# A change to a kernel

A Trainium2 kernel in Tile for eight cores. Each change is traced through the code before it is run; then its result is given, and at the end why.

## The inputs

From the reference program:

~~~python
kernel_name = 'mk_flamingo_gated_d1_seqx_r2_031799'
~~~

The reference program's inputs, by name, type and shape, before any split over the cores:

~~~text
x: bfloat16 [4, 1024, 512]
ctx_1024: bfloat16 [4, 1024, 512]
g_xattn: bfloat16 [1]
g_ffn: bfloat16 [1]
L0_xattn_Wq: bfloat16 [512, 512]
L0_xattn_bq: bfloat16 [512]
L0_xattn_Wk: bfloat16 [512, 512]
L0_xattn_bk: bfloat16 [512]
L0_xattn_Wv: bfloat16 [512, 512]
L0_xattn_bv: bfloat16 [512]
L0_xattn_Wo: bfloat16 [512, 512]
L0_xattn_bo: bfloat16 [512]
L0_ffn_router_w: bfloat16 [16, 512]
L0_ffn_router_b: bfloat16 [16]
L0_ffn_w1: bfloat16 [16, 512, 2048]
L0_ffn_b1: bfloat16 [16, 2048]
L0_ffn_w2: bfloat16 [16, 2048, 512]
L0_ffn_b2: bfloat16 [16, 512]
~~~

## The kernel

This version passes the check below. Lines that stand in the diff are not repeated here, as marked.

~~~python
# ... lines 1 to 4 stand in the diff
F32 = mybir.dt.float32
BF16 = mybir.dt.bfloat16
I32 = mybir.dt.int32
U32 = mybir.dt.uint32
ALU = mybir.AluOpType
ACT = mybir.ActivationFunctionType
AX = mybir.AxisListType
GROUPS = [list(range(8))]
P = 128
D = 512
NT = 4096
TPC = 512
TT = 4
E = 16
CAP = 640
SA = 256
SB = CAP - SA
DFF = 2048
FC = DFF // P
SC = 32.0 ** -0.5
def input_shard_spec():
    return {
        "L0_ffn_w1": (("core_a", "core_b", "hbm"), None, None),
        "L0_ffn_b1": (("core_a", "core_b", "hbm"), None),
        "L0_ffn_w2": (("core_a", "core_b", "hbm"), None, None),
        "L0_ffn_b2": (("core_a", "core_b", "hbm"), None),
    }
CW = 128 * 3 + 16 * 2 + 4 + 6
def const_tables():
    c = np.zeros((128, CW), np.float32)
    c[:, 0:128] = np.eye(128)
    c[:, 128:256] = np.arange(128)[None, :]
    c[:, 256:384] = np.triu(np.ones((128, 128)), 1)
    e = np.arange(16)
    c[:, 384:400] = ((e % 2) * 2048 + (e // 2) * 256)[None, :]
    c[:, 400:416] = (4096 + (e % 2) * 3072 + (e // 2) * 128)[None, :]
    for r in range(8):
        for h in range(4):
            c[r * 4 + h, 416 + h] = 1.0
        for h in range(6):
            c[r * 6 + h, 420 + h] = 1.0
    tok = np.zeros((8 * 128, TT), np.float32)
    for r in range(8):
        for t in range(TT):
            tok[r * 128:(r + 1) * 128, t] = (t // 2) * 2048 + r * 256 + (t % 2) * 128 + np.arange(128)
    msk = np.zeros((8 * 8, 128), np.float32)
    for r in range(8):
        msk[r * 8: r * 8 + r] = 1.0
    return c, tok, msk
def kernel(tc, ins, outs):
    nc = tc.nc
    full = lambda h: h[tuple(slice(None) for _ in h.shape)]
    ins = {k: full(v) for k, v in ins.items()}
    out = full(outs[0])
    x_d = ins["x"].rearrange("b s d -> (b s) d")
    ctx_d = ins["ctx_1024"].rearrange("b s d -> (b s) d")
    out_d = out.rearrange("b s d -> (b s) d")
    pid = nc.partition_id()
    with tc.manual_schedule():
        fast_body(tc, nc, ins, x_d, ctx_d, out_d, pid)
# ... lines 65 to 70 stand in the diff
    with (
        tc.tile_pool(name="cst", bufs=1) as cst,
# ... lines 73 to 97 stand in the diff
            for c in range(4):
                nc.sync.dma_start_transpose(out=WT[n][:, c, :], in_=ins["L0_xattn_" + n][:, c * P:(c + 1) * P])
        brows = cst.tile([40, P], BF16, name="brows")
        G_.dma_start(out=brows[0:4, :], in_=ins["L0_xattn_bq"].rearrange("(a p) -> a p", p=P))
        G_.dma_start(out=brows[4:8, :], in_=ins["L0_xattn_bk"].rearrange("(a p) -> a p", p=P))
        G_.dma_start(out=brows[8:40, :], in_=ins["L0_ffn_b1"].rearrange("e (a p) -> (e a) p", p=P))
        gg = cst.tile([P, 2], BF16, name="gg")
        G_.dma_start(out=gg[:, 0:1], in_=ins["g_xattn"].unsqueeze(0).to_broadcast([P, 1]))
        G_.dma_start(out=gg[:, 1:2], in_=ins["g_ffn"].unsqueeze(0).to_broadcast([P, 1]))
        bvb = cst.tile([P, D], BF16, name="bvb")
        G_.dma_start(out=bvb[:], in_=ins["L0_xattn_bv"].unsqueeze(0).to_broadcast([P, D]))
        bob = cst.tile([P, D], BF16, name="bob")
        rbb = cst.tile([P, E], BF16, name="rbb")
        rw = cst.tile([E, D], BF16, name="rw")
        b2b = cst.tile([P, 2, D], BF16, name="b2b")
        tokf = cst.tile([P, TT], F32, name="tokf")
# ... lines 114 to 121 stand in the diff
        V_.memset(ones[:], 1.0)
        ones_f = cst.tile([P, 1], F32, name="ones_f")
        V_.memset(ones_f[:], 1.0)
        eb = cst.tile([P, 2], F32, name="eb")
# ... lines 126 to 138 stand in the diff
        xnT = st1.tile([P, 4, TPC], BF16, name="xnT")
        xr = act.tile([P, TT, D], F32, name="xr")
        QT = st1.tile([P, 4, TPC], BF16, name="QT")
        KT = st1.tile([P, 4, 1024], BF16, name="KT")
        V = st1.tile([P, 8, D], BF16, name="V")
        AT = act.tile([P, 4, TPC], BF16, name="AT")
        def ln1_stats(h):
            mv = wrk.tile([P, 2, 2], F32, name="mv")
            for i in range(2):
                st = wrk.tile([P, 6], F32, name="bnst", bufs=4)
                V_.bn_stats(out=st[:], in_=x_sb[:, 2 * h + i, :])
                V_.bn_aggr(out=mv[:, i, :], in_=st[:])
            ve = wrk.tile([P, 2], F32, name="ve")
            V_.tensor_scalar(out=ve[:], in0=mv[:, :, 1], scalar1=1e-5, scalar2=None, op0=ALU.add)
            rs = wrk.tile([P, 2], F32, name="rs")
            G_.tensor_tensor(out=rs[:], in0=ve[:], in1=mhalf[:], op=ALU.pow)
            return mv, rs
        def ln1_apply(h, mv, rs, i):
            t = 2 * h + i
            xn = wrk.tile([P, D], BF16, name="xn")
            V_.tensor_scalar(out=xn[:], in0=x_sb[:, t, :], scalar1=mv[:, i, 0:1], scalar2=rs[:, i:i + 1], op0=ALU.subtract, op1=ALU.mult)
            return xn
# ... lines 161 to 167 stand in the diff
            for c in range(4):
                T_.matmul(ps[:], lhsT=WT["Wk"][:, c, g * P:(g + 1) * P], rhs=ctxT[:, c, h * 512:(h + 1) * 512], start=(c == 0), stop=(c == 3))
            V_.tensor_scalar(out=KT[:, g, h * 512:(h + 1) * 512], in0=ps[:], scalar1=bcol[:, 4 + g:5 + g], scalar2=None, op0=ALU.add)
        def q_proj(g, h):
            ps = misc([P, 256], F32)
            for c in range(4):
                T_.matmul(ps[:], lhsT=WT["Wq"][:, c, g * P:(g + 1) * P], rhs=xnT[:, c, h * 256:(h + 1) * 256], start=(c == 0), stop=(c == 3))
            V_.tensor_scalar(out=QT[:, g, h * 256:(h + 1) * 256], in0=ps[:], scalar1=bcol[:, g:g + 1], scalar2=None, op0=ALU.add)
        def v_proj(kt, b):
            ps = misc([P, 256], F32)
            for c in range(4):
                T_.matmul(ps[:], lhsT=ctxT[:, c, kt * P:(kt + 1) * P], rhs=WT["Wv"][:, c, b * 256:(b + 1) * 256], start=(c == 0), stop=(c == 3))
            V_.tensor_tensor(out=V[:, kt, b * 256:(b + 1) * 256], in0=ps[:], in1=bvb[:, b * 256:(b + 1) * 256], op=ALU.add)
        scopy = lambda out, in_: S_.activation(out=out, in_=in_, func=ACT.Copy)
        vcopy = lambda out, in_: V_.tensor_copy(out=out, in_=in_)
# ... lines 183 to 189 stand in the diff
        bps = misc([P, 40], BF16)
        T_.transpose(bps[:], brows[:], ident[0:40, 0:40])
        V_.tensor_copy(out=bcol[:], in_=bps[:])
        q_proj(0, 0)
        k_proj(0, 0)
        k_proj(0, 1)
        G_.dma_start(out=bob[:], in_=ins["L0_xattn_bo"].unsqueeze(0).to_broadcast([P, D]))
        G_.dma_start(out=rbb[:], in_=ins["L0_ffn_router_b"].unsqueeze(0).to_broadcast([P, E]))
        G_.dma_start(out=rw[:], in_=ins["L0_ffn_router_w"])
        G_.dma_start(out=b2b[:], in_=ins["L0_ffn_b2"].unsqueeze(0).to_broadcast([P, 2, D]))
        G_.dma_start(out=tokf[:], in_=tok_d[bass.ds(pid * 128, 128), :])
        G_.dma_start(out=mskf[:], in_=msk_d[bass.ds(pid * 8, 8), :])
        for e in range(2):
            for c in range(4):
                nc.sync.dma_start(out=w1s[:, e, c, :], in_=ins["L0_ffn_w1"][e, c * P:(c + 1) * P, :])
        for e in range(2):
            for c in range(4):
                nc.sync.dma_start(out=w2s[:, e, 4 * c:4 * c + 4, :], in_=ins["L0_ffn_w2"][e, c * 512:(c + 1) * 512, :].rearrange("(f p) d -> p f d", p=P))
        pts = {}
# ... lines 209 to 217 stand in the diff
                    for i in range(2):
                        b = 32 * (2 * j + i)
                        T_.matmul(sp[j][:, i, k, :], lhsT=KT[b:b + 32, g, kt * P:(kt + 1) * P], rhs=QT[b:b + 32, g, h * 256:(h + 1) * 256],
                                  start=(k == 0), stop=True, skip_group_check=(k == 1))
            pts[u] = []
            for j in range(2):
                pt = wrk.tile([P, 2, 2, 256], BF16, name="pt", bufs=6)
                S_.activation(out=pt[:], in_=sp[j][:], func=ACT.Exp, scale=SC)
                pts[u].append(pt)
        def avsm(u):
            h, g, kp = unit(u)
            if kp == 0:
                acc[0] = psA.tile([P, 2, 256], F32, name="acc")
            a = acc[0]
            pt = pts.pop(u)
            for k in range(2):
                kt = 2 * kp + k
                for hd in range(4):
                    T_.matmul(a[32 * hd:32 * hd + 32, 0, :], lhsT=V[:, kt, (4 * g + hd) * 32:(4 * g + hd) * 32 + 32], rhs=pt[hd // 2][:, hd % 2, k, :],
                              start=(kt == 0), stop=(kt == 7), skip_group_check=True)
                for hd in range(4):
# ... lines 239 to 249 stand in the diff
        M = act.tile([P, TT, E], BF16, name="M")
        x2fs = {}
        x2Ts = {}
        def o_proj(t):
            ps = misc([P, 512], F32)
            for g in range(4):
                T_.matmul(ps[:], lhsT=AT[:, g, t * P:(t + 1) * P], rhs=WT["Wo"][:, g, :], start=(g == 0), stop=(g == 3))
            V_.scalar_tensor_tensor(out=xr[:, t, :], in0=ps[:], scalar=tg[:, 0:1], in1=xr[:, t, :], op0=ALU.mult, op1=ALU.add)
            st = wrk.tile([P, 6], F32, name="bnst", bufs=4)
            V_.bn_stats(out=st[:], in_=xr[:, t, :])
            mv = wrk.tile([P, 2], F32, name="mv2")
            V_.bn_aggr(out=mv[:], in_=st[:])
            ve = wrk.tile([P, 1], F32, name="ve2")
            V_.tensor_scalar(out=ve[:], in0=mv[:, 1:2], scalar1=1e-5, scalar2=None, op0=ALU.add)
            rs = wrk.tile([P, 1], F32, name="rs2")
            G_.tensor_tensor(out=rs[:], in0=ve[:], in1=mhalf[:, 0:1], op=ALU.pow)
            return mv, rs
        def ln2_apply(t, mv, rs):
            x2f = wrk.tile([P, D], F32, name="x2f")
            V_.tensor_scalar(out=x2f[:], in0=xr[:, t, :], scalar1=mv[:, 0:1], scalar2=rs[:], op0=ALU.subtract, op1=ALU.mult)
            x2b = wrk.tile([P, D], BF16, name="x2b")
            G_.tensor_copy(out=x2b[:], in_=x2f[:])
            nc.sync.dma_start(out=x2m[t // 2, (t % 2) * P:(t % 2 + 1) * P, :], in_=x2b[:])
            x2fs[t] = x2f
        def x2_transpose(t):
            tp = misc([P, 4, P], F32)
            for c in range(4):
                T_.transpose(tp[:, c, :], x2fs[t][:, c * P:(c + 1) * P], identf)
            x2T = wrk.tile([P, 4, P], F32, name="x2T")
            V_.tensor_copy(out=x2T[:], in_=tp[:])
            x2Ts[t] = x2T
        def router(t):
            lp = misc([P, E], F32)
            for c in range(4):
                T_.matmul(lp[:], lhsT=x2Ts[t][:, c, :], rhs=rwT[:, c, :], start=(c == 0), stop=(c == 3))
            lg = wrk.tile([P, E], F32, name="lg")
            V_.tensor_tensor(out=lg[:], in0=lp[:], in1=rbb[:], op=ALU.add)
            idxu = wrk.tile([P, 8], U32, name="idxu")
            V_.max_with_indices(out_max=vals[:, t, :], out_indices=idxu[:], in_=lg[:])
            V_.tensor_copy(out=idxf[:, t, :], in_=idxu[:, 0:2])
            V_.tensor_tensor(out=oh[:, t], in0=iota[:, 0:E].unsqueeze(1).to_broadcast([P, 2, E]),
# ... lines 291 to 307 stand in the diff
            pp = misc([P, 2, E], F32)
            for t in range(2):
# ... lines 310 to 316 stand in the diff
            V_.tensor_scalar(out=g1[:], in0=aA[:, 0:2, :], scalar1=128.0, scalar2=None, op0=ALU.is_ge)
            g2 = wrk.tile([P, 2, 2], F32, name="g2a")
            V_.tensor_scalar(out=g2[:], in0=aA[:, 0:2, :], scalar1=256.0, scalar2=1000.0, op0=ALU.is_ge, op1=ALU.mult)
            lo = wrk.tile([P, 2, 2], F32, name="loa")
            V_.scalar_tensor_tensor(out=lo[:], in0=g1[:], scalar=-128.0, in1=aA[:, 0:2, :], op0=ALU.mult, op1=ALU.add)
            hi = wrk.tile([P, 2, 2], F32, name="hia")
# ... lines 323 to 329 stand in the diff
                for k in range(2):
                    oh_hi = wrk.tile([P, 48], F32, name="oh_hi", bufs=3)
                    V_.tensor_scalar(out=oh_hi[:, 0:rows], in0=iota[:, 0:rows], scalar1=hi[:, t, k:k + 1], scalar2=tokf[:, t:t + 1], op0=ALU.is_equal, op1=ALU.mult)
# ... lines 333 to 342 stand in the diff
            ip = misc([P, nh], F32)
            T_.matmul(ip[:], lhsT=Ta[0:rows, :], rhs=cf[0:rows, col:col + nh], start=True, stop=True)
            idg = wrk.tile([P, 6], I32, name="idg")
            V_.tensor_scalar(out=idg[:, 0:nh], in0=ip[:], scalar1=float(NT - 1), scalar2=None, op0=ALU.min)
            return idg
        def gather_x(idg, nh, src):
            xgs = []
            for b in range(nh):
                xg = wrk.tile([P, D], BF16, name="xg", bufs=6)
                G_.indirect_dma_start(out=xg[:], out_offset=None, in_=src, in_offset=bass.IndirectOffsetOnAxis(ap=idg[:, b:b + 1], axis=0))
                xgs.append(xg)
            return xgs
# ... lines 355 to 420 stand in the diff
            st["Ta"] = table(*st["hla"], 2, 4)
# ... lines 422 to 480 stand in the diff
        def sm4(name):
            return act.tile([P, TT, 2], F32, name=name)
        def pos_b():
            pp = misc([P, 5, E], F32)
            first = True
            for t in range(4):
                for h in range(2):
                    T_.matmul(pp[:, t, :], lhsT=mskf[:], rhs=cntR[h][:], start=first, stop=False, skip_group_check=True)
# ... lines 489 to 495 stand in the diff
            tmp = act.tile([P, TT, 2, E], F32, name="tmpB")
            V_.tensor_tensor(out=tmp[:], in0=oh[:], in1=pp[:, 0:4, :].unsqueeze(2).to_broadcast([P, TT, 2, E]), op=ALU.mult)
            pos = sm4("pos")
            V_.tensor_reduce(out=pos[:], in_=tmp[:], axis=AX.X, op=ALU.add)
            V_.tensor_tensor(out=tmpA[:, 2:4], in0=oh[:, 2:4], in1=pp[:, 4:5, :].unsqueeze(2).to_broadcast([P, 2, 2, E]), op=ALU.mult)
            V_.tensor_reduce(out=aA[:, 2:4, :], in_=tmpA[:, 2:4], axis=AX.X, op=ALU.add)
            am = sm4("am")
            V_.tensor_scalar(out=am[:], in0=aA[:], scalar1=float(SA), scalar2=None, op0=ALU.min)
            b = sm4("bslot")
            V_.tensor_tensor(out=b[:], in0=pos[:], in1=am[:], op=ALU.subtract)
            kept = sm4("kept")
            V_.tensor_scalar(out=kept[:], in0=pos[:], scalar1=float(CAP), scalar2=None, op0=ALU.is_lt)
            V_.memset(isA[:, 2:4, :], 0.0)
            V_.tensor_scalar(out=isA[:, 0:2, :], in0=aA[:, 0:2, :], scalar1=float(SA), scalar2=None, op0=ALU.is_lt)
            inB = sm4("inB")
            V_.scalar_tensor_tensor(out=inB[:], in0=b[:], scalar=float(SB), in1=kept[:], op0=ALU.is_lt, op1=ALU.mult)
            V_.tensor_tensor(out=inB[:], in0=inB[:], in1=isA[:], op=ALU.is_gt)
            g1 = sm4("g1b")
            V_.tensor_scalar(out=g1[:], in0=b[:], scalar1=128.0, scalar2=None, op0=ALU.is_ge)
            blk = sm4("blk")
            V_.scalar_tensor_tensor(out=blk[:], in0=b[:], scalar=256.0, in1=g1[:], op0=ALU.is_ge, op1=ALU.add)
            lo = sm4("lob")
            V_.scalar_tensor_tensor(out=lo[:], in0=blk[:], scalar=-128.0, in1=b[:], op0=ALU.mult, op1=ALU.add)
            hi = sm4("hib")
            V_.scalar_tensor_tensor(out=hi[:], in0=idxf[:], scalar=3.0, in1=blk[:], op0=ALU.mult, op1=ALU.add)
            dr = sm4("dr")
            V_.tensor_scalar(out=dr[:], in0=inB[:], scalar1=-1000.0, scalar2=1000.0, op0=ALU.mult, op1=ALU.add)
            V_.tensor_tensor(out=hi[:], in0=hi[:], in1=dr[:], op=ALU.add)
            st["b"] = (b, blk, kept, inB)
            return hi, lo
        def rows_and_gates():
            b, blk, kept, inB = st["b"]
            tb = act.tile([P, TT, 2, E], F32, name="tmpB")
            rA, rB = sm4("rA"), sm4("rB")
            V_.tensor_tensor(out=tb[:], in0=oh[:], in1=cf[:, 384:400].unsqueeze(1).unsqueeze(1).to_broadcast([P, TT, 2, E]), op=ALU.mult)
            V_.tensor_reduce(out=rA[:], in_=tb[:], axis=AX.X, op=ALU.add)
            V_.tensor_tensor(out=rA[:], in0=rA[:], in1=aA[:], op=ALU.add)
            keptA = sm4("keptA")
            V_.tensor_tensor(out=keptA[:], in0=isA[:], in1=kept[:], op=ALU.mult)
            V_.tensor_tensor(out=rA[:], in0=rA[:], in1=keptA[:], op=ALU.mult)
            V_.tensor_tensor(out=tb[:], in0=oh[:], in1=cf[:, 400:416].unsqueeze(1).unsqueeze(1).to_broadcast([P, TT, 2, E]), op=ALU.mult)
            V_.tensor_reduce(out=rB[:], in_=tb[:], axis=AX.X, op=ALU.add)
            V_.tensor_tensor(out=rB[:], in0=rB[:], in1=b[:], op=ALU.add)
            V_.scalar_tensor_tensor(out=rB[:], in0=blk[:], scalar=896.0, in1=rB[:], op0=ALU.mult, op1=ALU.add)
            V_.tensor_tensor(out=rB[:], in0=rB[:], in1=inB[:], op=ALU.mult)
            V_.tensor_tensor(out=rowi[:], in0=rA[:], in1=rB[:], op=ALU.add)
            dv = act.tile([P, TT], F32, name="dv")
            V_.tensor_tensor(out=dv[:], in0=vals[:, :, 1], in1=vals[:, :, 0], op=ALU.subtract)
            ev = act.tile([P, TT], F32, name="ev")
            for i in range(2):
                G_.tensor_tensor(out=ev[:, 2 * i:2 * i + 2], in0=eb[:], in1=dv[:, 2 * i:2 * i + 2], op=ALU.pow)
            gt = sm4("gt")
            den = act.tile([P, TT], F32, name="den")
            V_.tensor_scalar(out=den[:], in0=ev[:], scalar1=1.0, scalar2=None, op0=ALU.add)
            V_.reciprocal(out=gt[:, :, 0], in_=den[:])
            V_.tensor_tensor(out=gt[:, :, 1], in0=gt[:, :, 0], in1=ev[:], op=ALU.mult)
            gk = sm4("gk")
            V_.tensor_tensor(out=gk[:], in0=gt[:], in1=kept[:], op=ALU.mult)
            dn2 = act.tile([P, TT], F32, name="dn2")
            V_.tensor_reduce(out=dn2[:], in_=gk[:], axis=AX.X, op=ALU.add)
            V_.tensor_scalar(out=dn2[:], in0=dn2[:], scalar1=1e-9, scalar2=None, op0=ALU.add)
            rd2 = act.tile([P, TT], F32, name="rd2")
            V_.reciprocal(out=rd2[:], in_=dn2[:])
# ... lines 559 to 608 stand in the diff
~~~

## The check

Each version is built for the chip and then run in the instruction-level simulator with its race detector on. The run must end, and the outputs must be finite and agree with the reference within bounds. A version can fail by a data race, a semaphore race, a deadlock, NaN or inf, wrong values, a read of memory that it has not written, or a refusal by the build. The simulator fills memory that was never written with NaN and refuses most reads of bytes that still belong to an earlier tile. Tile gives a tile its slot at its first write; tiles of one tag take their slots in the order in which the code first writes them, while other ready work may be reordered; a deadlock over slots is found when the kernel is built. The race detector takes semaphore waits and drains, with what follows from them, as order. Queue order serves between TensorE's matmuls and transposes, except in the row-tile case below; on another engine it does not order a compute instruction's write after an earlier compute instruction's read, whatever the distance. It also counts as data races, when nothing orders them, two engines on one PSUM bank and 32-partition quadrant, reads included; two matmuls from different row tiles of one tiling mode into one bank and quadrant; and two Pool instructions in which different Q7 cores both read or both write the same 16 partitions, the cores being counted from each operand's start partition. A wait on an engine's compute instruction covers its earlier compute instructions. Most reads of SBUF or PSUM bytes last written under another tensor's name are refused, padding included.

## Change 1, to the kernel above

~~~diff
--- before.py
+++ after.py
@@ -1,4 +1,5 @@
 import numpy as np
+import ml_dtypes
 import concourse.bass as bass
 from concourse import mybir
 from concourse.kernels.custom_comms.mesh import tile_mesh_allgather_device, tile_mesh_alltoall_device
@@ -65,6 +66,7 @@
 def fast_body(tc, nc, ins, x_d, ctx_d, out_d, pid):
     cc_np, tok_np, msk_np = const_tables()
     c_d = nc.inline_tensor(cc_np)
+    b_d = nc.inline_tensor(np.concatenate([np.eye(128), np.triu(np.ones((128, 128)), 1)], 1).astype(ml_dtypes.bfloat16))
     tok_d = nc.inline_tensor(tok_np)
     msk_d = nc.inline_tensor(msk_np)
     V_, G_, S_, T_ = nc.vector, nc.gpsimd, nc.scalar, nc.tensor
@@ -73,25 +75,51 @@
         tc.tile_pool(name="wts", bufs=1) as wts,
         tc.tile_pool(name="act", bufs=1) as act,
         tc.tile_pool(name="wrk", bufs=2) as wrk,
-        tc.tile_pool(name="psS", bufs=3, space=bass.MemoryType.PSUM) as psS,
-        tc.tile_pool(name="psA", bufs=1, space=bass.MemoryType.PSUM) as psA,
-        tc.tile_pool(name="psM", bufs=1, space=bass.MemoryType.PSUM) as psM,
         tc.tile_pool(name="drm", bufs=1, space=bass.MemoryType.DRAM) as drm,
     ):
+        NYA, NYB = 4096, 6144
+        x2m = drm.tile([2, 256, D], BF16, name="x2m")
+        x2a = drm.tile([NT, D], BF16, name="x2a")
+        ymA = drm.tile([2, SA, D], BF16, name="ymA")
+        ymB = drm.tile([6, P, D], BF16, name="ymB")
+        ya = drm.tile([NYA + NYB, D], BF16, name="ya")
+        om = drm.tile([TT, P, D], BF16, name="om")
+        oa = drm.tile([TT, 8, P, D], BF16, name="oa")
+        cntR = [act.tile([8, E], F32, name=f"cntR{h}") for h in range(2)]
+        Tas = [act.tile([48, P], F32, name=f"Ta{h}") for h in range(2)]
+        shared = [x2a[:], ya[:], oa[:], cntR[0][:], cntR[1][:], Tas[0][:], Tas[1][:]]
         st1_cm = tc.tile_pool(name="st1", bufs=1)
         st1 = st1_cm.__enter__()
+        def pool(name, bufs, **kw):
+            cm = tc.tile_pool(name=name, bufs=bufs, **kw)
+            return cm, cm.__enter__()
+        PS = dict(space=bass.MemoryType.PSUM, reuse_waits="tile")
+        psS_cm, psS = pool("psS", 2, **PS)
+        psA_cm, psA = pool("psA", 1, **PS)
+        psM_cm, psM0 = pool("psM", 3, **PS)
+        cur = {"m": psM0}
         def misc(shape, dt):
-            return psM.tile(shape, dt, name="mps")
+            return cur["m"].tile(shape, dt, name="mps")
+        sem_i = [0]
+        def send(dst, src, **kw):
+            cc = cur["cc"]
+            sem = cc.sems[sem_i[0]]
+            sem_i[0] += 1
+            inc = cc.remote_dma_broadcast_einops(dst, src, remote_sem=sem, **kw)
+            cc.wait_inc(sem, inc, acquire=[dst])
         x_sb = st1.tile([P, TT, D], BF16, name="x_sb")
         cf = cst.tile([P, CW], F32, name="cf")
         ctxT = st1.tile([P, 4, 1024], BF16, name="ctxT")
-        raw = {n: st1.tile([P, 4, D], BF16, name="raw_" + n) for n in ("Wk", "Wq")}
+        rawq = st1.tile([P, 4, D], BF16, name="rawq")
         WT = {n: (act if n == "Wo" else st1).tile([P, 4, D], BF16, name="T_" + n) for n in ("Wk", "Wq", "Wv", "Wo")}
+        cb = cst.tile([P, 2 * P], BF16, name="cb")
         S_.dma_start(out=x_sb[:, 0:2, :], in_=x_d[bass.ds(pid * TPC, 256), :].rearrange("(t p) d -> p t d", p=P))
+        S_.dma_start(out=cb[:], in_=b_d[:, :])
+        S_.dma_start(out=rawq[:], in_=ins["L0_xattn_Wq"].rearrange("(t p) d -> p t d", p=P))
         S_.dma_start(out=cf[:], in_=c_d[:, :])
-        S_.dma_start(out=raw["Wk"][:], in_=ins["L0_xattn_Wk"].rearrange("(t p) d -> p t d", p=P))
-        S_.dma_start(out=raw["Wq"][:], in_=ins["L0_xattn_Wq"].rearrange("(t p) d -> p t d", p=P))
         S_.dma_start(out=x_sb[:, 2:4, :], in_=x_d[bass.ds(pid * TPC + 256, 256), :].rearrange("(t p) d -> p t d", p=P))
+        for c in range(4):
+            nc.sync.dma_start_transpose(out=WT["Wk"][:, c, :], in_=ins["L0_xattn_Wk"][:, c * P:(c + 1) * P])
         for c in range(4):
             nc.sync.dma_start_transpose(out=ctxT[:, c, :], in_=ctx_d[bass.ds((pid // 2) * 1024, 1024), c * P:(c + 1) * P])
         for n in ("Wv", "Wo"):
@@ -114,8 +142,8 @@
         mskf = cst.tile([8, P], F32, name="mskf")
         w1s = wts.tile([P, 2, 4, DFF], BF16, name="w1s")
         w2s = wts.tile([P, 2, FC, D], BF16, name="w2s")
-        ident = cst.tile([P, P], BF16, name="ident")
-        V_.tensor_copy(out=ident[:], in_=cf[:, 0:128])
+        ident = cb[:, 0:P]
+        tri = cb[:, P:2 * P]
         identf = cf[:, 0:128]
         iota = cf[:, 128:256]
         ones = cst.tile([P, P], BF16, name="ones")
@@ -126,13 +154,13 @@
         V_.memset(eb[:], 2.718281828459045)
         mhalf = cst.tile([P, 2], F32, name="mhalf")
         V_.memset(mhalf[:], -0.5)
-        tri = cst.tile([P, P], BF16, name="tri")
         tg = cst.tile([P, 2], F32, name="tg")
-        S_.activation(out=tg[:], in_=gg[:], func=ACT.Tanh)
+        def tg_init():
+            S_.activation(out=tg[:], in_=gg[:], func=ACT.Tanh)
         def transpose_g(n, g, evac):
             ps = misc([P, 4, P], BF16)
             for c in range(4):
-                T_.transpose(ps[:, c, :], raw[n][:, g, c * P:(c + 1) * P], ident[:])
+                T_.transpose(ps[:, c, :], rawq[:, g, c * P:(c + 1) * P], ident)
             evac(out=WT[n][:, :, g * P:(g + 1) * P], in_=ps[:])
         bcol = cst.tile([P, 40], F32, name="bcol")
         rwT = cst.tile([P, 4, E], F32, name="rwT")
@@ -161,7 +189,7 @@
         def xn_transpose(t, xn, evac):
             ps = misc([P, 4, P], BF16)
             for c in range(4):
-                T_.transpose(ps[:, c, :], xn[:, c * P:(c + 1) * P], ident[:])
+                T_.transpose(ps[:, c, :], xn[:, c * P:(c + 1) * P], ident)
             evac(out=xnT[:, :, t * P:(t + 1) * P], in_=ps[:])
         def k_proj(g, h, ps=None):
             ps = misc([P, 512], F32)
@@ -183,7 +211,6 @@
         mvA, rsA = ln1_stats(0)
         xn0 = ln1_apply(0, mvA, rsA, 0)
         xn1 = ln1_apply(0, mvA, rsA, 1)
-        transpose_g("Wk", 0, scopy)
         transpose_g("Wq", 0, scopy)
         xn_transpose(0, xn0, scopy)
         xn_transpose(1, xn1, scopy)
@@ -209,9 +236,15 @@
         acc = {}
         def unit(u):
             return u // 16, (u // 4) % 4, u % 4
+        s_n = [0]
+        def s_tile():
+            if "s3" not in cur:
+                return psS.tile([P, 2, 2, 256], F32, name="sps")
+            s_n[0] += 1
+            return (cur["s3"] if s_n[0] % 3 == 1 else psS).tile([P, 2, 2, 256], F32, name="sps")
         def scores(u):
             h, g, kp = unit(u)
-            sp = [psS.tile([P, 2, 2, 256], F32, name="sps") for _ in range(2)]
+            sp = [s_tile() for _ in range(2)]
             for k in range(2):
                 kt = 2 * kp + k
                 for j in range(2):
@@ -239,11 +272,11 @@
                     T_.matmul(a[32 * hd:32 * hd + 32, 1, :], lhsT=ones[:, 0:32], rhs=pt[hd // 2][:, hd % 2, k, :],
                               start=False, stop=(kt == 7), skip_group_check=True)
             if kp == 3:
+                ac = wrk.tile([P, 2, 256], F32, name="ac")
+                V_.tensor_copy(out=ac[:], in_=a[:])
                 r = wrk.tile([P, 256], F32, name="rsm")
-                V_.reciprocal(out=r[:], in_=a[:, 1, :])
-                V_.tensor_tensor(out=AT[:, g, h * 256:(h + 1) * 256], in0=a[:, 0, :], in1=r[:], op=ALU.mult)
-        x2m = drm.tile([2, 256, D], BF16, name="x2m")
-        x2a = drm.tile([NT, D], BF16, name="x2a")
+                V_.reciprocal(out=r[:], in_=ac[:, 1, :])
+                G_.tensor_tensor(out=AT[:, g, h * 256:(h + 1) * 256], in0=ac[:, 0, :], in1=r[:], op=ALU.mult)
         idxf = act.tile([P, TT, 2], F32, name="idxf")
         vals = act.tile([P, TT, 8], F32, name="vals")
         oh = act.tile([P, TT, 2, E], F32, name="oh")
@@ -291,17 +324,15 @@
                              in1=idxf[:, t, :].unsqueeze(2).to_broadcast([P, 2, E]), op=ALU.is_equal)
             V_.tensor_tensor(out=M[:, t, :], in0=oh[:, t, 0, :], in1=oh[:, t, 1, :], op=ALU.add)
         def x2_send(h):
-            tile_mesh_allgather_device(tc, x2a[h * 2048:(h + 1) * 2048, :], x2m[h], replica_groups=GROUPS, stream="x")
-        cntR = [act.tile([8, E], F32, name=f"cntR{h}") for h in range(2)]
+            send(x2a[h * 2048:(h + 1) * 2048, :].flatten(), x2m[h].flatten(), repeat="R c -> S (R c)")
         def counts(h):
             cps = misc([1, E], F32)
             for i in range(2):
                 T_.matmul(cps[:], lhsT=ones[:, 0:1], rhs=M[:, 2 * h + i, :], start=(i == 0), stop=(i == 1))
             cnt = wrk.tile([1, E], F32, name="cnt")
             V_.tensor_copy(out=cnt[:], in_=cps[:])
-            tile_mesh_allgather_device(tc, cntR[h][:], cnt[:], "R p c -> S (R p) c", replica_groups=GROUPS, stream="r")
+            send(cntR[h][:], cnt[:], repeat="R p c -> S (R p) c")
         aA = act.tile([P, TT, 2], F32, name="aA")
-        rowA = act.tile([P, 2, 2], F32, name="rowA")
         isA = act.tile([P, TT, 2], F32, name="isA")
         tmpA = act.tile([P, TT, 2, E], F32, name="tmpA")
         def pos_a():
@@ -310,7 +341,7 @@
                 T_.matmul(pp[:, t, :], lhsT=mskf[:], rhs=cntR[0][:], start=(t == 0), stop=False, skip_group_check=True)
                 for u in range(t):
                     T_.matmul(pp[:, t, :], lhsT=ones[:], rhs=M[:, u, :], start=False, stop=False, skip_group_check=True)
-                T_.matmul(pp[:, t, :], lhsT=tri[:], rhs=M[:, t, :], start=False, stop=True, skip_group_check=True)
+                T_.matmul(pp[:, t, :], lhsT=tri, rhs=M[:, t, :], start=False, stop=True, skip_group_check=True)
             V_.tensor_tensor(out=tmpA[:, 0:2], in0=oh[:, 0:2], in1=pp[:].unsqueeze(2).to_broadcast([P, 2, 2, E]), op=ALU.mult)
             V_.tensor_reduce(out=aA[:, 0:2, :], in_=tmpA[:, 0:2], axis=AX.X, op=ALU.add)
             g1 = wrk.tile([P, 2, 2], F32, name="g1a")
@@ -323,7 +354,7 @@
             V_.scalar_tensor_tensor(out=hi[:], in0=idxf[:, 0:2, :], scalar=2.0, in1=g1[:], op0=ALU.mult, op1=ALU.add)
             V_.tensor_tensor(out=hi[:], in0=hi[:], in1=g2[:], op=ALU.add)
             return hi, lo
-        def table(hi, lo, nt, nh):
+        def table(hi, lo, nt, nh, mid=()):
             rows = 8 * nh
             Tp = misc([rows, P], F32)
             for t in range(nt):
@@ -333,10 +364,12 @@
                     oh_lo = wrk.tile([P, P], F32, name="oh_lo", bufs=3)
                     V_.tensor_scalar(out=oh_lo[:], in0=iota, scalar1=lo[:, t, k:k + 1], scalar2=None, op0=ALU.is_equal)
                     T_.matmul(Tp[:], lhsT=oh_hi[:, 0:rows], rhs=oh_lo[:], start=(t == 0 and k == 0), stop=(t == nt - 1 and k == 1))
+                if t < len(mid):
+                    mid[t]()
             Ts = wrk.tile([48, P], F32, name="Ts")
             V_.tensor_copy(out=Ts[0:rows], in_=Tp[:])
-            Ta = wrk.tile([48, P], F32, name="Ta")
-            tile_mesh_alltoall_device(tc, Ta[0:rows], Ts[0:rows], "R (S h) l -> S (R h) l", replica_groups=GROUPS, stream="r")
+            Ta = Tas[0 if nh == 4 else 1]
+            send(Ta[0:rows], Ts[0:rows], rearrange="R (S h) l -> S (R h) l")
             return Ta
         def gather_idx(Ta, nh, col):
             rows = 8 * nh
@@ -355,66 +388,69 @@
         def x_block(xg, XT, b, nb, evac):
             ps = misc([P, 4, P], BF16)
             for c in range(4):
-                T_.transpose(ps[:, c, :], xg[:, c * P:(c + 1) * P], ident[:])
+                T_.transpose(ps[:, c, :], xg[:, c * P:(c + 1) * P], ident)
             evac(out=XT[:, b // nb, :, (b % nb) * P:(b % nb + 1) * P], in_=ps[:])
         def rw_prep():
             rps = misc([P, 4, E], BF16)
             for c in range(4):
                 T_.transpose(rps[:, c, :], rw[:, c * P:(c + 1) * P], ident[0:E, 0:E])
             V_.tensor_copy(out=rwT[:], in_=rps[:])
-            V_.tensor_copy(out=tri[:], in_=cf[:, 256:384])
         def xr_init(t):
             V_.scalar_tensor_tensor(out=xr[:, t, :], in0=bob[:], scalar=tg[:, 0:1], in1=x_sb[:, t, :], op0=ALU.mult, op1=ALU.add)
         fill = {u: [] for u in range(-1, 40)}
         def at(u, f, *a):
             fill[u].append((f, a))
-        for i in range(4):
-            at(i, v_proj, 2 * i, 0)
-            at(i, v_proj, 2 * i + 1, 0)
-        at(0, transpose_g, "Wk", 1, vcopy)
         at(0, transpose_g, "Wq", 1, vcopy)
         at(0, k_proj, 1, 0)
-        at(1, k_proj, 1, 1)
-        at(2, q_proj, 1, 0)
         for i in range(8):
-            at(4 + i, v_proj, i, 1)
-        for g, s in ((2, 3), (3, 7)):
-            at(s, transpose_g, "Wk", g, vcopy)
-            at(s, transpose_g, "Wq", g, vcopy)
-            at(s + 1, k_proj, g, 0)
-            at(s + 2, k_proj, g, 1)
-            at(s + 3, q_proj, g, 0)
+            at(1 + i // 2, v_proj, i, 0)
+        at(2, tg_init)
+        at(2, k_proj, 1, 1)
+        at(3, q_proj, 1, 0)
+        at(5, transpose_g, "Wq", 2, vcopy)
+        at(5, k_proj, 2, 0)
+        at(6, k_proj, 2, 1)
+        at(7, q_proj, 2, 0)
+        for i, u in enumerate((7, 7, 9, 10, 11, 11, 12, 12)):
+            at(u, v_proj, i, 1)
+        at(8, transpose_g, "Wq", 3, vcopy)
+        at(8, k_proj, 3, 0)
+        at(9, k_proj, 3, 1)
+        at(10, q_proj, 3, 0)
         lnb = {}
         def lnb_stats():
             lnb["s"] = ln1_stats(1)
+        def lnb_a(i):
+            lnb[i] = ln1_apply(1, *lnb["s"], i)
         def lnb_x(i):
-            xn = ln1_apply(1, *lnb["s"], i)
-            xn_transpose(2 + i, xn, vcopy)
-        at(7, lnb_stats)
-        at(8, lnb_x, 0)
-        at(9, lnb_x, 1)
-        at(10, rw_prep)
-        at(9, xr_init, 0)
-        at(10, xr_init, 1)
-        at(13, xr_init, 2)
-        at(14, xr_init, 3)
-        for g in range(4):
-            at(12 + g, q_proj, g, 1)
+            xn_transpose(2 + i, lnb[i], vcopy)
+        at(6, lnb_stats)
+        at(9, lnb_a, 0)
+        at(10, lnb_a, 1)
+        at(10, lnb_x, 0)
+        at(12, lnb_x, 1)
+        for t in range(4):
+            at(12 + t, xr_init, t)
+        at(13, rw_prep)
+        at(13, q_proj, 0, 1)
+        at(13, q_proj, 1, 1)
+        at(14, q_proj, 2, 1)
+        at(15, q_proj, 3, 1)
         st = {}
         def ochain(t):
             st["ln", t] = o_proj(t)
         def lchain(t):
             ln2_apply(t, *st["ln", t])
-        at(17, ochain, 0)
-        at(18, ochain, 1)
-        at(18, lchain, 0)
-        at(19, x2_transpose, 0)
-        at(19, lchain, 1)
-        at(20, x2_send, 0)
-        at(20, x2_transpose, 1)
+        at(18, ochain, 0)
+        at(19, ochain, 1)
+        at(19, lchain, 0)
+        at(20, lchain, 1)
+        at(20, x2_transpose, 0)
+        at(21, x2_transpose, 1)
         at(21, router, 0)
-        at(21, router, 1)
-        at(22, counts, 0)
+        at(22, router, 1)
+        at(23, counts, 0)
+        at(23, x2_send, 0)
         def s_posa():
             st["hla"] = pos_a()
         def s_taba():
@@ -422,59 +458,73 @@
         def s_idxa():
             st["idg"] = gather_idx(st["Ta"], 4, 416)
         at(26, s_posa)
-        at(27, s_taba)
-        at(31, s_idxa)
+        at(28, s_taba)
         scores(0)
-        for u in range(32):
+        for u in range(16):
+            for f, a in fill[u]:
+                f(*a)
+            if u:
+                avsm(u - 1)
+            if u < 15:
+                scores(u + 1)
+        psM_cm.__exit__(None, None, None)
+        cc_cm = tc.collective(replica_groups=GROUPS, shared_outs=shared, sems=18)
+        cur["cc"] = cc_cm.__enter__()
+        ps3_cm, cur["s3"] = pool("ps3", 1, **PS)
+        psN_cm, cur["m"] = pool("psN", 1, **PS)
+        scores(16)
+        avsm(15)
+        for u in range(16, 32):
             if u + 1 < 32:
                 scores(u + 1)
             for f, a in fill[u]:
                 f(*a)
             avsm(u)
-        st1_cm.__exit__(None, None, None)
+        for cm in (psN_cm, ps3_cm, psA_cm, psS_cm, st1_cm):
+            cm.__exit__(None, None, None)
+        psH_cm, psH = pool("psH", 3, **PS)
+        psY_cm, psY = pool("psY", 2, **PS)
+        psO_cm, cur["m"] = pool("psO", 3, **PS)
         st2_cm = tc.tile_pool(name="st2", bufs=1, reuse_waits="tile")
         st2 = st2_cm.__enter__()
-        NYA, NYB = 4096, 6144
-        ymA = drm.tile([2, SA, D], BF16, name="ymA")
-        ymB = drm.tile([6, P, D], BF16, name="ymB")
-        ya = drm.tile([NYA + NYB, D], BF16, name="ya")
         XTA = act.tile([P, 2, 4, SA], BF16, name="XTA")
         XTB = st2.tile([P, 2, 4, SB], BF16, name="XTB")
         hTs = {}
         def mm1(e, f, XT, n):
             if f == 0:
                 hTs[e] = st2.tile([P, FC, SB], BF16, name="hT", bufs=2)
-            if f % 2 == 0:
-                st["hp"] = psS.tile([P, 2, 512], F32, name="sps")
-            hp = st["hp"]
-            for c in range(4):
-                T_.matmul(hp[:, f % 2, 0:n], lhsT=w1s[:, e, c, f * P:(f + 1) * P], rhs=XT[:, e, c, :], start=(c == 0), stop=(c == 3))
-            S_.activation(out=hTs[e][:, f, 0:n], in_=hp[:, f % 2, 0:n], func=ACT.Gelu, bias=bcol[:, 8 + e * FC + f:9 + e * FC + f])
+            hp = psH.tile([P, 512], F32, name="hp")
+            for c in range(4):
+                T_.matmul(hp[:, 0:n], lhsT=w1s[:, e, c, f * P:(f + 1) * P], rhs=XT[:, e, c, :], start=(c == 0), stop=(c == 3))
+            S_.activation(out=hTs[e][:, f, 0:n], in_=hp[:, 0:n], func=ACT.Gelu, bias=bcol[:, 8 + e * FC + f:9 + e * FC + f])
         def mm2(e, s, dst):
-            yp = psS.tile([P, 2, 512], F32, name="sps")
+            yp = psY.tile([P, 512], F32, name="yp")
             for f in range(FC):
-                T_.matmul(yp[:, 0, :], lhsT=hTs[e][:, f, s * P:(s + 1) * P], rhs=w2s[:, e, f, :], start=(f == 0), stop=(f == FC - 1))
+                T_.matmul(yp[:], lhsT=hTs[e][:, f, s * P:(s + 1) * P], rhs=w2s[:, e, f, :], start=(f == 0), stop=(f == FC - 1))
             yb = wrk.tile([P, D], BF16, name="yb")
-            V_.tensor_tensor(out=yb[:], in0=yp[:, 0, :], in1=b2b[:, e, :], op=ALU.add)
+            V_.tensor_tensor(out=yb[:], in0=yp[:], in1=b2b[:, e, :], op=ALU.add)
             nc.sync.dma_start(out=dst, in_=yb[:])
+        s_idxa()
         xgA = gather_x(st["idg"], 4, x2a[0:2048, :])
         ochain(2)
         ochain(3)
         lchain(2)
         lchain(3)
-        x2_transpose(2)
         for b in range(4):
             x_block(xgA[b], XTA, b, 2, scopy)
+        mm1(0, 0, XTA, SA)
+        x2_transpose(2)
+        mm1(0, 1, XTA, SA)
         x2_transpose(3)
+        mm1(0, 2, XTA, SA)
+        router(2)
+        mm1(0, 3, XTA, SA)
+        router(3)
+        mm1(0, 4, XTA, SA)
+        mm1(0, 5, XTA, SA)
+        counts(1)
         x2_send(1)
-        mm1(0, 0, XTA, SA)
-        router(2)
-        mm1(0, 1, XTA, SA)
-        router(3)
-        mm1(0, 2, XTA, SA)
-        mm1(0, 3, XTA, SA)
-        counts(1)
-        for f in range(4, 16):
+        for f in range(6, 14):
             mm1(0, f, XTA, SA)
         rowi = act.tile([P, TT, 2], I32, name="rowi")
         gw = act.tile([P, TT, 2], F32, name="gw")
@@ -489,7 +539,7 @@
                     first = False
                 for u in range(t):
                     T_.matmul(pp[:, t, :], lhsT=ones[:], rhs=M[:, u, :], start=False, stop=False, skip_group_check=True)
-                T_.matmul(pp[:, t, :], lhsT=tri[:], rhs=M[:, t, :], start=False, stop=True, skip_group_check=True)
+                T_.matmul(pp[:, t, :], lhsT=tri, rhs=M[:, t, :], start=False, stop=True, skip_group_check=True)
             T_.matmul(pp[:, 4, :], lhsT=mskf[:], rhs=cntR[0][:], start=False, stop=False, skip_group_check=True)
             T_.matmul(pp[:, 4, :], lhsT=ones[:], rhs=M[:, 0, :], start=False, stop=False, skip_group_check=True)
             T_.matmul(pp[:, 4, :], lhsT=ones[:], rhs=M[:, 1, :], start=False, stop=True, skip_group_check=True)
@@ -559,50 +609,47 @@
             V_.tensor_tensor(out=gw[:], in0=gk[:], in1=rd2[:].unsqueeze(2).to_broadcast([P, TT, 2]), op=ALU.mult)
             V_.tensor_scalar(out=gw[:], in0=gw[:], scalar1=tg[:, 1:2], scalar2=None, op0=ALU.mult)
         hlb = pos_b()
+        for f in range(14, 16):
+            mm1(0, f, XTA, SA)
         for f in range(0, 4):
             mm1(1, f, XTA, SA)
-        TaB = table(*hlb, 4, 6)
-        for f in range(4, 16):
+        TaB = table(*hlb, 4, 6, mid=[lambda f=f: mm1(1, f, XTA, SA) for f in range(4, 8)])
+        for f in range(8, 16):
             mm1(1, f, XTA, SA)
         mm2(0, 0, ymA[0, 0:P, :])
         idB = gather_idx(TaB, 6, 420)
         xgB = gather_x(idB, 6, x2a[:, :])
         mm2(0, 1, ymA[0, P:2 * P, :])
-        tile_mesh_allgather_device(tc, ya[0:2048, :], ymA[0], replica_groups=GROUPS, stream="y")
+        send(ya[0:2048, :].flatten(), ymA[0].flatten(), repeat="R c -> S (R c)")
         for b in range(6):
             x_block(xgB[b], XTB, b, 3, vcopy)
             if b == 2:
                 mm2(1, 0, ymA[1, 0:P, :])
         mm2(1, 1, ymA[1, P:2 * P, :])
-        tile_mesh_allgather_device(tc, ya[2048:4096, :], ymA[1], replica_groups=GROUPS, stream="y")
+        send(ya[2048:4096, :].flatten(), ymA[1].flatten(), repeat="R c -> S (R c)")
         rows_and_gates()
         for e in range(2):
             for f in range(16):
                 mm1(e, f, XTB, SB)
-        with tc.collective(replica_groups=GROUPS, shared_outs=[ya[NYA:, :]], sems=6, stream="y") as cc:
-            for i in range(6):
-                mm2(i // 3, i % 3, ymB[i])
-                dst = ya[NYA + i * 1024:NYA + (i + 1) * 1024, :]
-                inc = cc.remote_dma_broadcast_einops(dst.flatten(), ymB[i].flatten(), remote_sem=cc.sems[i], repeat="R c -> S (R c)")
-                cc.wait_inc(cc.sems[i], inc, acquire=[dst])
-        om = drm.tile([TT, P, D], BF16, name="om")
-        oa = drm.tile([TT, 8, P, D], BF16, name="oa")
+        for i in range(6):
+            mm2(i // 3, i % 3, ymB[i])
+            send(ya[NYA + i * 1024:NYA + (i + 1) * 1024, :].flatten(), ymB[i].flatten(), repeat="R c -> S (R c)")
         ygs = []
         for t in range(TT):
             for k in range(2):
                 yg = st2.tile([P, D], BF16, name="yg", bufs=8)
                 G_.indirect_dma_start(out=yg[:], out_offset=None, in_=ya[:, :], in_offset=bass.IndirectOffsetOnAxis(ap=rowi[:, t, k:k + 1], axis=0))
                 ygs.append(yg)
-        with tc.collective(replica_groups=GROUPS, shared_outs=[oa[:]], sems=4, stream="o") as cc:
-            for t in range(TT):
-                a1 = wrk.tile([P, D], F32, name="a1")
-                V_.scalar_tensor_tensor(out=a1[:], in0=ygs[2 * t][:], scalar=gw[:, t, 0:1], in1=xr[:, t, :], op0=ALU.mult, op1=ALU.add)
-                ob = wrk.tile([P, D], BF16, name="ob")
-                V_.scalar_tensor_tensor(out=ob[:], in0=ygs[2 * t + 1][:], scalar=gw[:, t, 1:2], in1=a1[:], op0=ALU.mult, op1=ALU.add)
-                nc.sync.dma_start(out=om[t], in_=ob[:])
-                inc = cc.remote_dma_broadcast_einops(oa[t].rearrange("r p d -> (r p d)"), om[t].flatten(), remote_sem=cc.sems[t], repeat="R c -> S (R c)")
-                cc.wait_inc(cc.sems[t], inc, acquire=[oa[t]])
+        for t in range(TT):
+            a1 = wrk.tile([P, D], F32, name="a1")
+            V_.scalar_tensor_tensor(out=a1[:], in0=ygs[2 * t][:], scalar=gw[:, t, 0:1], in1=xr[:, t, :], op0=ALU.mult, op1=ALU.add)
+            ob = wrk.tile([P, D], BF16, name="ob")
+            V_.scalar_tensor_tensor(out=ob[:], in0=ygs[2 * t + 1][:], scalar=gw[:, t, 1:2], in1=a1[:], op0=ALU.mult, op1=ALU.add)
+            nc.sync.dma_start(out=om[t], in_=ob[:])
+            send(oa[t].rearrange("r p d -> (r p d)"), om[t].flatten(), repeat="R c -> S (R c)")
         ov = out_d.rearrange("(r t p) d -> t r p d", r=8, t=TT)
         for t in range(TT):
             S_.dma_start(out=ov[t], in_=oa[t])
-        st2_cm.__exit__(None, None, None)
+        cc_cm.__exit__(None, None, None)
+        for cm in (st2_cm, psO_cm, psY_cm, psH_cm):
+            cm.__exit__(None, None, None)
~~~

### Trace

1. Hunks in order.
 - Imports gain `ml_dtypes`; `b_d` holds eye and triu in bf16.
 - PSUM pools become `psS`(2), `psA`(1), `psM`(3), opened by hand with `reuse_waits="tile"`. DRAM tiles and `cntR` move to the front, and `Tas` and `send` are added.
 - `raw` shrinks to `rawq`; Wk is loaded by `dma_start_transpose`; `cb` supplies `ident` and `tri`.
 - `tg_init` is deferred; transposes take `ident` without `[:]`.
 - `s_tile` takes every third tile from `ps3` and the others from `psS` once `ps3` is open; `avsm` copies to `ac`, and Pool multiplies.
 - The mesh helpers become `send` on one collective with `sems=18`.
 - `table` gets `mid`; the fill schedule is rewritten; the unit loop splits at 16; pools swap twice.
 - `mm1`/`mm2` use `psH`/`psY`; the tail has sends and late exits.

2. PSUM banks. An `sps` tile is 2·2·256·4 = 4 KiB, two banks. First phase: 4 + 1 + 3 = 8. After `psM_cm.__exit__`: 4 + 1 + 2 (`ps3`) + 1 (`psN`) = 8. Last phase: `psH` 3 + `psY` 2 + `psO` 3 = 8. Exactly full each time. Exits run `psN, ps3, psA, psS, st1`, the reverse of opening. New tiles over old banks wait on their old owners through `reuse_waits="tile"`, the argument already on `st2`.

3. SBUF. `st1` loses `raw_Wk` (4·512·2 = 4 KiB), and `wrk` gains `ac` (2·512·4 = 4 KiB). `Ta` leaves `wrk` (two of 512 B) and `Tas` enters `act` (two of 512 B). `cb` at 512 B replaces `ident` plus `tri`, 512 B. No growth to add up.

4. Is the Wk layout the same? Old: `WT[p, c, gP+q] = W[gP+q, cP+p]`. New: `in_=ins["L0_xattn_Wk"][:, c*P:(c+1)*P]` transposed into `WT["Wk"][:, c, :]` gives `[p, j] = W[j, cP+p]`. Equal. The destination is SBUF, bf16, on the same sync queue as the other transposes, so no second transposing stream appears.

5. Names. `ident` is an access pattern; `ident[0:40, 0:40]` and `ident[0:E, 0:E]` slice it. `tri` is `cb[:, P:2*P]`, triu(1), the content formerly copied from `cf[:, 256:384]`. `tg` is now written in fill 2, and its first reader is `xr_init` in fill 12.

6. Does any score read K or Q early? In the first loop fill[u] precedes `scores(u+1)`. Unit 4 is scored at u=3: k(1,0) at 0, k(1,1) at 2, q(1,0) at 3. Unit 8 at u=7: Wq 2 at 5, k at 5 and 6, q at 7. Unit 12 at u=11: k at 8 and 9, q at 10. Unit 16 needs q(0,1), from fill 13; `xnT` columns 256..511 come from `lnb_x` at 10 and 12, after `lnb_a` at 9 and 10. All are earlier.

7. V. `avsm(u-1)` runs after fill[u]. `avsm(0)` at 1 needs blocks 0,1: `1 + i // 2` gives 1. `avsm(3)` at 4 needs 6,7: given at 4. Column half 1: `avsm(8)` at 9 needs 0,1, at 7; `avsm(9)` at 10 needs 2,3, at 9 and 10; `avsm(10)` at 11 needs 4,5, at 11; `avsm(11)` at 12 needs 6,7, at 12. Met each time, the last without slack.

8. Slots. After the split, unit 16 takes `ps3` then `psS`; unit 17 takes `psS` then `ps3`, whose earlier tile is freed by the exp of unit 16. At most two units hold `pt`: 4 of 6. `psN` has one slot, but every `misc` is evacuated before the next `misc`; `table` holds `Tp` across `mid`, yet `mid` calls `mm1`, which uses `psH`. `x2f` (2 slots): 0 and 1 are transposed at 20 and 21, then 2 and 3 are written. `mv2`, two slots: `ochain(2)`, `ochain(3)`, then `lchain` of both. Nothing waits on a later release.

9. The new Pool multiply: `G_.tensor_tensor(out=AT..., in0=ac[:, 0, :], in1=r[:])`. The Trainium skill's PSUM page says GpSimd cannot touch PSUM; `ac` and `r` are both SBUF, so it is legal. All operands start at partition 0, so each core stays on its own partitions. `o_proj(0)` at 18 follows `avsm(15)` in program order, and Tile adds the wait across engines.

10. Sends: counts 2, x 2, tables 2, A outputs 2, B outputs 6, output 4 = 18, matching `sems=18`. `sem_i` never repeats, so no increment can meet another send's wait. Every destination range is written once: two halves of `x2a`, `cntR[0]`/`cntR[1]`, `Tas[0]`/`Tas[1]`, eight ranges of `ya`, four of `oa`. A fast peer therefore cannot overwrite data still being read. Sources `cnt` and `Ts` have two slots and two uses each.

11. Can the inline waits block in a ring? Every core issues `remote_dma_broadcast_einops` before its own `wait_inc`, in the same order, and no core's send k depends on a peer's send beyond k-1. `x2_send(0)` at 23 follows `lchain` at 19 and 20, and `counts(0)` follows `router(1)` at 22. No cycle is visible.

12. Shapes. `x2a[h*2048:...].flatten()` has 8·256·512 elements against `x2m[h]` with 256·512, the "R c -> S (R c)" form of the former `ymB` send. The `cntR` pattern equals the helper's string; the table uses the former alltoall string through `rearrange=`. Whether that keyword exists is not on printed lines.

13. Are reads inside the collective ordered? The matmuls in `gather_idx` read `Ta[0:rows]`, the gathers read `x2a` and `ya`, and `S_.dma_start(out=ov[t], in_=oa[t])` runs before `cc_cm.__exit__`. Each follows `wait_inc(sem, inc, acquire=[dst])`, which names exactly those bytes. All 4096 + 6144 rows of `ya` are acquired before the indirect gathers.

14. FFN order. `hT` has two slots: A e0, A e1, then B e0 after both `mm2(0, ·)`, and B e1 after `mm2(1, ·)`. `mid` runs f = 4..7 after 0..3, then 8..15: all sixteen once. `hp[:, 0:n]` is written and read over the same n. `XTB`, `yg` and `hT` take old `st1` space under `reuse_waits="tile"`.

15. Exit order: the collective closes first, then `st2, psO, psY, psH`, all LIFO. Pools opened before the collective close inside it; no printed line forbids that.

16. Weighing: no race, stale read or cycle was found. The riskiest new access is the remote write into SBUF `cntR`/`Tas` read inside one long collective, closed by `acquire=[dst]` with one semaphore per send. What remains open is builder behaviour around the long collective. The forecast is a pass.

Verdict before the run: it passes the check (chance of passing: 72 in 100).

### Result

The version passed the check.

## Why change 1 passed

A near version failed with a data race:

~~~text
   bass_rust.RaceCondition: Serialization hazard on a cycle of cores: each core sends the next a remote DMA, all can be in flight at once, and on each core one crossbar transpose can be in flight together with the DMA that arrives and the one it sends.
   core 0 > core 1: I-145 (complete once core 1's semaphore $255 >= 8); core 1's transpose I-173 (complete once core 1's semaphore $122 >= 48)
   core 1 > core 0: I-145 (complete once core 0's semaphore $255 >= 6); core 0's transpose I-173 (complete once core 0's semaphore $122 >= 48)
~~~

From that version to this one:

~~~diff
--- before.py
+++ after.py
@@ -101,8 +101,7 @@
         def misc(shape, dt):
             return cur["m"].tile(shape, dt, name="mps")
-        cc_cm = tc.collective(replica_groups=GROUPS, shared_outs=shared, sems=18)
-        cc = cc_cm.__enter__()
         sem_i = [0]
         def send(dst, src, **kw):
+            cc = cur["cc"]
             sem = cc.sems[sem_i[0]]
             sem_i[0] += 1
@@ -470,4 +469,6 @@
                 scores(u + 1)
         psM_cm.__exit__(None, None, None)
+        cc_cm = tc.collective(replica_groups=GROUPS, shared_outs=shared, sems=18)
+        cur["cc"] = cc_cm.__enter__()
         ps3_cm, cur["s3"] = pool("ps3", 1, **PS)
         psN_cm, cur["m"] = pool("psN", 1, **PS)
~~~

The weak point is where the single collective opens. Four groups of crossbar transposes, Wk, ctxT, Wv and Wo, go out near the top through `nc.sync.dma_start_transpose`. In the near version `cc_cm.__enter__()` stood beside `misc`, ahead of them. The message shows the result: remote I-145 goes from core 0 to core 1 and from core 1 to core 0, and can be in flight with transpose I-173 on both.

The rule is in the message, and the Trainium skill's page on debugging hangs gives the same cycle of cores: on each core one transpose overlaps the arriving write and the one sent, with a hard DMA hang measured on trn2 for transposes that overlap remote DMAs into and out of each core's SBUF.

In the passing version `cur["cc"] = cc_cm.__enter__()` follows `psM_cm.__exit__` and the 16-unit loop, so all transposes are traced first. The two versions differ only in that placement, so the run ties the hazard to it. In the near version no `send` is traced ahead of the transposes, so I-145, numbered before I-173, would be the collective's opening traffic; the builder lines that emit it are not printed. Tile serializes transposes against remote DMA sends, yet the message shows that this did not keep I-173 apart from I-145 in the near version. With the opening traced after the transposes, likely each core sends only after its own transposes, which breaks the cycle even if a peer still transposes. The starting kernel likewise called its mesh helpers only from fill 20 on. `send` reads `cur["cc"]` late, first in fill 23.

The trace in hindsight. The forecast was right, but the trace never tested the hazard that the near version met. Step 4 asked only about a second transposing stream and set no transpose against a remote DMA. Step 16 therefore named the wrong riskiest place. Step 11 is false in "the inline waits": `wait_inc` by default executes nothing and holds no engine; later accesses to the `acquire=` buffers wait. Its conclusion, no ring, stands. The bank totals of 8, the 18 sends, and the fill orders for K, Q and V recount correctly. Step 12 left the `rearrange=` keyword open and step 15 the pool exits inside the collective; the build and run settle both. Step 15 is also wrong in "all LIFO": the four pools close in reverse order among themselves, but the collective was opened before them and closes before them. Step 2 rested on the unprinted behaviour of `reuse_waits="tile"`.

To carry over. When a change moves or merges collectives in a kernel with crossbar transposes, check that opening the collective and its first remote DMA are kept apart from every crossbar transpose, here by placing them after the last one, and not only that the data buffers are ordered.
